# A change to a kernel

A Trainium2 kernel in Tile. Each change is traced through the code before it is run; then its result is given, and at the end why.

## The inputs

From the reference program:

~~~python
kernel_name = 'mk_flamingo_gated_d1_seqx_r2_0bf9e9'
~~~

The reference program's inputs, by name, type and shape:

~~~text
x: float32 [16, 256, 1024]
ctx_512: float32 [16, 256, 256]
g_xattn: float32 [1]
g_ffn: float32 [1]
L0_ffn_w_cls: float32 [64, 1024]
L0_ffn_bias: float32 [64]
L0_ffn_w_gate_up: float32 [32, 1024, 1024]
L0_ffn_w_down: float32 [32, 512, 1024]
~~~

## The kernel

This version passes the check below.

~~~python
import math
from contextlib import ExitStack
import concourse.bacc as bacc
import concourse.bass as bass
import concourse.tile as tile
from concourse import bass_utils, mybir
from concourse._compat import with_exitstack
F16 = mybir.dt.float16
F32 = mybir.dt.float32
I32 = mybir.dt.int32
AF = mybir.ActivationFunctionType
ALU = mybir.AluOpType
AX = mybir.AxisListType
PSUM = bass.MemoryType.PSUM
DRAM = bass.MemoryType.DRAM
P = 128
B, S, H = 16, 256, 1024
CT = 256
QH, KV, D, G = 32, 8, 32, 4
T = B * S
NT = T // P
E, Z, TOPK = 32, 32, 8
NE = E + Z
I = 512
CAP = 512
NB = CAP // P
HC = H // P
IC = I // P
ROW = H + E
WS = 64.0
SIZES = (128, 160, 192, 256, 320, 384, 448, 512)
EPS = 1e-5
TUNE = dict(hint=0, pc={n: (3, 3, 2, 0) if n > 256 else (2, 2, 2, 0) for n in SIZES}, hi=(), lo=(), r=(0, 0), q=(1, 1), x=0)
@with_exitstack
def block_kernel(ctx, tc, x, ctxv, g_xattn, g_ffn, w_cls, bias, w_gu, w_dn, out, nb=B, moe=True, ne=E):
    nc = tc.nc
    xf = x.rearrange("b s h -> (b s) h")
    cp = ctx.enter_context(tc.tile_pool(name="cp", bufs=1))
    dp = ctx.enter_context(tc.tile_pool(name="dp", bufs=1, space=DRAM))
    sp = ctx.enter_context(tc.tile_pool(name="shared", bufs=1))
    stg = [sp.tile([P, 4096], F32, name=f"stg{i}") for i in range(3)]
    wg = [sp.tile([P, 8192], F16, name=f"wg{i}") for i in range(3)]
    wd = [sp.tile([P, 8192], F16, name=f"wd{i}") for i in range(2)]
    xb = [sp.tile([P, 8192], F16, name=f"xb{i}") for i in range(2)]
    actx = ExitStack()
    atp = actx.enter_context(tc.tile_pool(name="atp", bufs=1))
    xg = dp.tile([T + P, ROW], F32, name="xg")
    cum = dp.tile([E * NT, P], F32, name="cum")
    ones_h = atp.tile([P, P], F16, name="ones_h")
    nc.gpsimd.memset(ones_h, 1.0)
    tri = atp.tile([P, P], F16, name="tri")
    nc.gpsimd.affine_select(tri, ones_h, pattern=[[1, P]], compare_op=ALU.is_ge,
                            fill=0.0, base=0, channel_multiplier=-1)
    ident = atp.tile([P, P], F16, name="ident")
    nc.gpsimd.affine_select(ident, tri, pattern=[[-1, P]], compare_op=ALU.is_ge,
                            fill=0.0, base=0, channel_multiplier=1)
    bias_b = atp.tile([P, NE], F32, name="bias_b")
    nc.sync.dma_start(bias_b, bias.rearrange("(o n) -> o n", o=1).to_broadcast([P, NE]))
    tg = cp.tile([P, 2], F32, name="tg")
    nc.sync.dma_start(tg[:, 0:1], g_xattn.rearrange("(o n) -> o n", o=1).to_broadcast([P, 1]))
    nc.sync.dma_start(tg[:, 1:2], g_ffn.rearrange("(o n) -> o n", o=1).to_broadcast([P, 1]))
    nc.scalar.activation(tg, tg, AF.Tanh)
    gscale = cp.tile([P, 1], F32, name="gscale")
    nc.vector.tensor_scalar_mul(gscale, tg[:, 1:2], 1.5 / WS)
    incl = cp.tile([P, NT + 1, E], F32, name="incl")
    nc.vector.memset(incl[:, 0], 0.0)
    bcol = atp.tile([E, B + 1], F32, name="bcol")
    nc.vector.memset(bcol[:, 0:1], 0.0)
    sloti = cp.tile([P, NB], I32, name="sloti")
    nc.gpsimd.iota(sloti, pattern=[[P, NB]], base=0, channel_multiplier=1)
    slot = cp.tile([P, NB], F32, name="slot")
    nc.vector.tensor_copy(slot, sloti)
    erowi = cp.tile([P, E], I32, name="erowi")
    nc.gpsimd.iota(erowi, pattern=[[NT, E]], base=0, channel_multiplier=0)
    erow = cp.tile([P, E], F32, name="erow")
    nc.vector.tensor_copy(erow, erowi)
    wch = atp.tile([P, HC, NE], F16, name="wch")
    wcl = atp.tile([P, HC, NE], F16, name="wcl")
    with tc.tile_pool(name="wp", bufs=1) as wp:
        wc = wp.tile([NE, H], F32, name="wc")
        nc.sync.dma_start(wc, w_cls)
        h16 = wp.tile([NE, H], F16, name="h16")
        nc.scalar.mul(h16, wc, WS)
        l16 = wp.tile([NE, H], F16, name="l16")
        nc.vector.scalar_tensor_tensor(l16, wc, WS, h16, op0=ALU.mult, op1=ALU.subtract)
        nc.sync.dma_start_transpose(wch, h16)
        nc.sync.dma_start_transpose(wcl, l16)
        zt = wp.tile([P, ROW], F32, name="zt")
        nc.vector.memset(zt, 0.0)
        nc.sync.dma_start(xg[T:, :], zt)
        zf = wp.tile([P, H], F32, name="zf")
        nc.gpsimd.memset(zf, 0.0)
        nc.sync.dma_start(out[T:, :], zf)
    p2 = actx.enter_context(tc.tile_pool(name="p2", bufs=2))
    p3 = actx.enter_context(tc.tile_pool(name="p3", bufs=3))
    ps_s = actx.enter_context(tc.tile_pool(name="ps_s", bufs=2, space=PSUM))
    ps_t = actx.enter_context(tc.tile_pool(name="ps_t", bufs=2, space=PSUM))
    ps_o = actx.enter_context(tc.tile_pool(name="ps_o", bufs=1, space=PSUM))
    ps_m = actx.enter_context(tc.tile_pool(name="ps_m", bufs=1, space=PSUM))
    qsrcs = [stg[0].bitcast(F16)[:, i * 4096 : i * 4096 + 4096].rearrange("p (h c) -> p h c", h=QH) for i in range(2)]
    ksrcs = [stg[1].bitcast(F16)[:, i * 2048 : i * 2048 + 2048].rearrange("p (j k c) -> p j k c", j=2, k=KV)
             for i in range(2)]
    cts = [stg[1][:, 2048 + i * 512 : 2560 + i * 512].rearrange("p (j k d) -> p j k d", j=2, k=KV) for i in range(2)]
    xns = [stg[1][:, 3072:], stg[2][:, 3072:]]
    pfs = [stg[2][:, i * 1024 : i * 1024 + 1024].rearrange("p (g s) -> p g s", g=G) for i in range(3)]
    qTs = [w.rearrange("p (h s) -> p h s", h=QH) for w in wg]
    quarters = [w[:, i * 2048 : i * 2048 + 2048] for w in wd for i in range(4)]
    phs = [quarters[i].rearrange("p (k g s) -> p k g s", k=2, g=G) for i in (0, 1, 4)]
    pls = [quarters[i].rearrange("p (k g s) -> p k g s", k=2, g=G) for i in (2, 3, 5)]
    kT2 = atp.tile([P, KV, S], F16, name="kT2")
    kTs = [quarters[6].rearrange("p (k s) -> p k s", k=KV), quarters[7].rearrange("p (k s) -> p k s", k=KV), kT2]
    xts = [w.bitcast(F32)[:, i * 2048 : i * 2048 + 2048].rearrange("p (j h) -> p j h", j=2) for w in xb for i in range(2)]
    vs = []
    for i in range(3):
        vv = atp.tile([P, 2, KV, 2, D + 1], F16, name=f"vv{i}")
        nc.gpsimd.memset(vv[:, :, :, 0, D : D + 1], 1.0)
        nc.gpsimd.memset(vv[:, :, :, 1, D : D + 1], 0.0)
        vs.append(vv)
    for i in range(2):
        nc.gpsimd.memset(ksrcs[i][:, :, :, 96:128], 0.0)
        nc.gpsimd.memset(ksrcs[i][:, :, :, 96:97], 1.0)
        nc.gpsimd.memset(qsrcs[i][:, :, 96:128], 0.0)
    mhalf = atp.tile([P, 2], F32, name="mhalf")
    nc.gpsimd.memset(mhalf, -0.5)
    def split_lo(eng, lo, full, hi):
        eng.tensor_sub(lo, full, hi)
    def ln_stats(xt, tagp):
        st = p3.tile([P, 2, 2, 6], F32, tag=tagp + "st", name="st")
        mv = p3.tile([P, 2, 2], F32, tag=tagp + "mv", name="mv")
        for j in range(2):
            for c in range(2):
                nc.vector.bn_stats(st[:, j, c, :], xt[:, j, c * 512 : c * 512 + 512])
            nc.vector.bn_aggr(mv[:, j, :], st[:, j])
        v = p3.tile([P, 2], F32, tag=tagp + "v", name="v")
        nc.vector.tensor_scalar_add(v, mv[:, :, 1], EPS)
        y = p3.tile([P, 2], F32, tag=tagp + "y", name="y")
        nc.gpsimd.tensor_tensor(y, v, mhalf, op=ALU.pow)
        yield
        yield
        t = p3.tile([P, 2], F32, tag=tagp + "t", name="t")
        nc.vector.scalar_tensor_tensor(t, y, -0.5, y, op0=ALU.mult, op1=ALU.mult)
        nc.vector.tensor_mul(t, t, v)
        nc.vector.scalar_tensor_tensor(y, t, 1.5, y, op0=ALU.add, op1=ALU.mult)
        nm = p3.tile([P, 2], F32, tag=tagp + "m", name="nm")
        nc.vector.scalar_tensor_tensor(nm, mv[:, :, 0], -1.0, y, op0=ALU.mult, op1=ALU.mult)
        return y, nm
    HI_DVE, LO_DVE = TUNE["hi"], TUNE["lo"]
    LO_ROUTE, LO_Q, ADD_X = [[nc.vector, nc.gpsimd][i] for i in TUNE["r"]], [[nc.vector, nc.gpsimd][i] for i in TUNE["q"]], [nc.vector, nc.gpsimd][TUNE["x"]]
    ISQ = 1.0 / math.sqrt(D)
    state = {}
    def stage_load(b):
        xt = xts[b % 4]
        nc.sync.dma_start(xt, x[b].rearrange("(j p) h -> p j h", p=P))
        ct = cts[b % 2]
        nc.sync.dma_start(ct.rearrange("p j k d -> p j (k d)"), ctxv[b].rearrange("(j p) c -> p j c", p=P))
        ks = ksrcs[b % 2]
        vv = vs[b % 3]
        kT = kTs[b % 3]
        qT = qTs[b % 3]
        state[b] = dict(xt=xt, vv=vv, kT=kT, qT=qT)
        yield
        nc.scalar.copy(vv[:, :, :, 0, :D], ct)
        nc.vector.tensor_sub(vv[:, :, :, 1, :D], ct, vv[:, :, :, 0, :D])
        nc.vector.tensor_copy(ks[:, :, :, 0:32], vv[:, :, :, 0, :D])
        nc.vector.tensor_copy(ks[:, :, :, 32:64], vv[:, :, :, 0, :D])
        nc.vector.tensor_copy(ks[:, :, :, 64:96], vv[:, :, :, 1, :D])
        for j in range(2):
            nc.sync.dma_start_transpose(kT[:, :, j * P : j * P + P], ks[:, j].rearrange("p k c -> p (k c)"))
        yield
        r, nm = yield from ln_stats(xt, "a")
        yield
        for j in range(2):
            xn = xns[j].rearrange("p (h d) -> p h d", h=QH)
            nc.scalar.activation(xns[j], xt[:, j], AF.Identity,
                                 bias=nm[:, j : j + 1], scale=r[:, j : j + 1])
            qs = qsrcs[j]
            nc.scalar.copy(qs[:, :, 0:32], xn)
            nc.vector.tensor_copy(qs[:, :, 64:96], qs[:, :, 0:32])
            split_lo(LO_Q[j], qs[:, :, 32:64], xn, qs[:, :, 0:32])
            for c in range(4):
                nc.sync.dma_start_transpose(qT[:, c * 8 : c * 8 + 8, j * P : j * P + P],
                                            qs[:, c * 8 : c * 8 + 8, :].rearrange("p h c -> p (h c)"))
            yield
            yield
    def stage_max(b):
        s = state[b]
        qT, kT = s["qT"], s["kT"]
        for q in range(2):
            rm = p2.tile([P, 2, 16], F32, tag="rm", name="rm")
            for h2 in range(8):
                for j in range(2):
                    sc = ps_s.tile([P, 2, S], F32, tag="sc", name="sc")
                    for u in range(2):
                        h = 16 * q + 2 * h2 + u
                        nc.tensor.matmul(sc[:, u, :], qT[:96, h, j * P : j * P + P], kT[:96, h // G, :],
                                         start=True, stop=True)
                    nc.vector.reduce_max(rm[:, j, 2 * h2 : 2 * h2 + 2], sc, axis=AX.X)
                if h2 < 7:
                    yield
            rmh = p2.tile([P, 2, 16], F16, tag="rmh", name="rmh")
            nc.vector.tensor_scalar_mul(rmh, rm, -1.0)
            rmT = ps_m.tile([16, 2, P], F16, tag="m", name="rmT")
            for j in range(2):
                nc.tensor.transpose(rmT[:, j, :], rmh[:, j, :], ident)
            rmS = p2.tile([16, 2, P], F16, tag="rmS", name="rmS")
            nc.vector.tensor_copy(rmS, rmT)
            nc.sync.dma_start(qT[96:97, 16 * q : 16 * q + 16, :], rmS.rearrange("h j s -> h (j s)"))
            yield
    def stage_soft(b):
        s = state[b]
        qT, kT, vv, xt = s["qT"], s["kT"], s["vv"], s["xt"]
        def probs(c, ph, pl):
            for k in range(2):
                st = ps_t.tile([P, G, S], F32, tag="st", name="st")
                for u in range(2):
                    nc.tensor.matmul(st[:, 2 * u : 2 * u + 2, :], kT[:97, c, k * P : k * P + P],
                                     qT[:97, c * G + 2 * u : c * G + 2 * u + 2, :], start=True, stop=True)
                pf = pfs[(16 * b + 2 * c + k) % 3]
                nc.scalar.activation(pf, st, AF.Exp, scale=ISQ)
                i = 2 * c + k
                if i in HI_DVE:
                    nc.vector.tensor_copy(ph[:, k], pf)
                else:
                    nc.scalar.activation(ph[:, k], st, AF.Exp, scale=ISQ)
                split_lo(nc.vector if i in LO_DVE else nc.gpsimd, pl[:, k], pf, ph[:, k])
                if k == 0:
                    yield
        def values(c, ph, pl):
            o = ps_o.tile([P, 2, G, D + 1], F32, tag="o", name="o")
            for j in range(2):
                for g in range(G):
                    n = 0
                    for a, w in ((ph, 0), (ph, 1), (pl, 0)):
                        for k in range(2):
                            nc.tensor.matmul(o[:, j, g, :], a[:, k, g, j * P : j * P + P], vv[:, k, c, w, :],
                                             start=n == 0, stop=n == 5)
                            n += 1
            rc = p3.tile([P, 2, G], F32, tag="rc", name="rc")
            nc.vector.reciprocal(rc, o[:, :, :, D])
            nc.vector.tensor_scalar_mul(rc, rc, tg[:, 0:1])
            t1 = p2.tile([P, 2, G, D], F32, tag="t1", name="t1")
            nc.vector.tensor_mul(t1, o[:, :, :, :D], rc.unsqueeze(3).to_broadcast([P, 2, G, D]))
            cs = slice(c * P, c * P + P)
            ADD_X.tensor_add(xt[:, :, cs], xt[:, :, cs], t1.rearrange("p j g d -> p j (g d)"))
        prev = None
        for c in range(KV):
            ph, pl = phs[(KV * b + c) % 3], pls[(KV * b + c) % 3]
            yield from probs(c, ph, pl)
            if prev:
                values(c - 1, *prev)
            prev = ph, pl
            yield
        values(KV - 1, *prev)
        nc.sync.dma_start(out[b * S : b * S + S, :].rearrange("(j p) h -> p j h", p=P), xt)
    def stage_route(b):
        x1 = state[b]["xt"]
        r2, nm2 = yield from ln_stats(x1, "b")
        yield
        rws, hTs = [], []
        for j in range(2):
            xn = p3.tile([P, H], F32, tag="xh", name="xn2")
            nc.scalar.activation(xn, x1[:, j], AF.Identity, bias=nm2[:, j : j + 1], scale=r2[:, j : j + 1])
            rw = p2.tile([P, ROW], F32, tag="row", name="row")
            row = rw.bitcast(F16)
            nc.scalar.copy(row[:, :H], xn)
            split_lo(LO_ROUTE[j], row[:, H : 2 * H], xn, row[:, :H])
            hT = p3.tile([P, 2 * HC, P], F16, tag="xh", name="hT")
            for u in range(2):
                nc.sync.dma_start_transpose(hT[:, u * HC : u * HC + HC, :], row[:, u * H : u * H + H])
            rws.append(rw)
            hTs.append(hT)
            yield
        yield
        yield
        lg = ps_m.tile([P, 2, NE], F32, tag="m", name="lg")
        for j in range(2):
            n = 0
            for c in range(HC):
                for u, w in ((0, wch), (0, wcl), (1, wch)):
                    nc.tensor.matmul(lg[:, j], hTs[j][:, u * HC + c], w[:, c, :], start=n == 0, stop=n == 3 * HC - 1)
                    n += 1
        yield
        mx = p2.tile([P, 2], F32, tag="mx", name="mx")
        nc.vector.reduce_max(mx, lg, axis=AX.X)
        nc.vector.tensor_scalar_mul(mx, mx, -1.0 / WS)
        sc = p2.tile([P, 2, NE], F32, tag="scr", name="scr", bufs=1)
        se = p2.tile([P, 2], F32, tag="se", name="se")
        for j in range(2):
            nc.scalar.activation(sc[:, j], lg[:, j], AF.Exp, bias=mx[:, j : j + 1], scale=1.0 / WS,
                                 accum_out=se[:, j : j + 1])
        yield
        nc.vector.reciprocal(se, se)
        nc.vector.tensor_mul(sc, sc, se.unsqueeze(2).to_broadcast([P, 2, NE]))
        zz = p2.tile([P, 2, NE], F32, tag="zz", name="zz", bufs=1)
        nc.vector.tensor_add(zz, sc, bias_b.unsqueeze(1).to_broadcast([P, 2, NE]))
        m8 = p2.tile([P, 2, 8], F32, tag="m8", name="m8")
        zr = p2.tile([P, 2, NE], F32, tag="zr", name="zr", bufs=1)
        for j in range(2):
            nc.vector.max(m8[:, j], zz[:, j])
            nc.vector.match_replace(zr[:, j], m8[:, j], zz[:, j], -3e38)
        mk = p2.tile([P, 2, NE], F16, tag="mk", name="mk", bufs=1)
        nc.vector.tensor_tensor(mk, zr, zz, op=ALU.not_equal)
        cT = ps_m.tile([E, 2, P], F32, tag="m", name="cT")
        nc.tensor.matmul(cT[:, 0], mk[:, 0, :E], tri, start=True, stop=True)
        nc.tensor.matmul(cT[:, 1], mk[:, 0, :E], ones_h, start=True, stop=False)
        nc.tensor.matmul(cT[:, 1], mk[:, 1, :E], tri, start=False, stop=True)
        cS = p2.tile([E, 2, P], F32, tag="cS", name="cS", bufs=1)
        nc.vector.tensor_scalar_add(cS, cT, bcol[:, b : b + 1])
        nc.vector.tensor_copy(bcol[:, b + 1 : b + 2], cS[:, 1, P - 1 : P])
        nc.sync.dma_start(cum.rearrange("(e j) p -> e j p", j=NT)[:, 2 * b : 2 * b + 2, :], cS)
        tt = ps_m.tile([P, 2, E], F32, tag="m", name="tt")
        nc.tensor.matmul(tt[:, 0], ones_h, mk[:, 0, :E], start=True, stop=True)
        for j in range(2):
            nc.tensor.matmul(tt[:, 1], ones_h, mk[:, j, :E], start=j == 0, stop=j == 1)
        nc.vector.tensor_add(incl[:, 2 * b + 1 : 2 * b + 3, :], tt,
                             incl[:, 2 * b : 2 * b + 1, :].to_broadcast([P, 2, E]))
        yield
        nc.vector.tensor_mul(sc, sc, mk)
        sm = p2.tile([P, 2, 2], F32, tag="sm", name="sm")
        nc.vector.reduce_sum(sm, sc.rearrange("p j (a e) -> p j a e", a=2), axis=AX.X)
        f = p2.tile([P, 2], F32, tag="f", name="f")
        nc.vector.scalar_tensor_tensor(f, sm[:, :, 0], 1e-20, sm[:, :, 1], op0=ALU.add, op1=ALU.add)
        nc.vector.reciprocal(f, f)
        g = p2.tile([P, 2], F32, tag="gz", name="g")
        nc.vector.scalar_tensor_tensor(g, sm[:, :, 1], 1.5, f, op0=ALU.mult, op1=ALU.mult)
        nc.vector.tensor_scalar_mul(f, f, gscale)
        nc.vector.scalar_tensor_tensor(f, g, 1.0, f, op0=ALU.add, op1=ALU.mult)
        for j in range(2):
            t = 2 * b + j
            nc.vector.tensor_scalar_mul(rws[j][:, H:], sc[:, j, :E], f[:, j : j + 1])
            nc.sync.dma_start(xg[t * P : t * P + P, :], rws[j])
        yield
    ex = {}
    def load(e, q):
        if q < 2:
            t = stg[q].rearrange("p (c a f) -> p c a f", c=HC, a=2)
            for a in range(2):
                nc.sync.dma_start(t[:, :, a, :], w_gu[e].rearrange("(c p) f -> p c f", p=P)[
                    :, :, a * I + q * 256 : a * I + q * 256 + 256])
        else:
            nc.sync.dma_start(stg[2].rearrange("p (c h) -> p c h", c=IC),
                              w_dn[e].rearrange("(c p) h -> p c h", p=P))
    def convert(e):
        for q in range(3):
            w = wd[e % 2] if q == 2 else wg[(1 + 2 * e + q) % 3]
            ex.setdefault(e, {}).setdefault("w", []).append(w)
            for k in range(4):
                src = stg[q][:, k * 1024 : k * 1024 + 1024]
                h = w[:, k * 1024 : k * 1024 + 1024]
                l = w[:, 4096 + k * 1024 : 5120 + k * 1024]
                nc.scalar.mul(h, src, WS)
                nc.vector.scalar_tensor_tensor(l, src, WS, h, op0=ALU.mult, op1=ALU.subtract)
                if k == 3 and e + 1 < ne:
                    load(e + 1, q)
                yield
    for b in range(-2, nb + 1):
        work = []
        if 0 <= b < nb:
            work.append(stage_soft(b))
        if 0 <= b + 1 < nb:
            work.append(stage_max(b + 1))
        if 0 <= b + 2 < nb:
            work.append(stage_load(b + 2))
        if 0 <= b - 1 < nb:
            work.append(stage_route(b - 1))
        if moe and b == nb:
            load(0, 2)
            work.append(convert(0))
        while work:
            work = [w for w in work if next(w, 1) is None]
        if moe and b == nb - 3:
            load(0, 0)
            load(0, 1)
    actx.close()
    if not moe:
        return
    rp = ctx.enter_context(tc.tile_pool(name="rpool", bufs=3))
    ap = ctx.enter_context(tc.tile_pool(name="apool", bufs=1))
    tp = ctx.enter_context(tc.tile_pool(name="tpool", bufs=2))
    ps_g = ctx.enter_context(tc.tile_pool(name="ps_g", bufs=2, space=PSUM))
    ps_y = ctx.enter_context(tc.tile_pool(name="ps_y", bufs=2, space=PSUM))
    ctx.enter_context(tc.manual_schedule())
    jt = cp.tile([P, NB, E], F32, name="jt")
    ridx = cp.tile([P, NB, E], I32, name="ridx")
    def locate(e0, e1):
        es = slice(e0, e1)
        for bk in range(NB):
            cmp = tp.tile([P, NT, e1 - e0], F16, tag="cg", name="cmp")
            nc.vector.tensor_scalar(cmp, incl[:, 1:, es], slot[:, bk : bk + 1], None, op0=ALU.is_le)
            nc.vector.reduce_sum(jt[:, bk, es], cmp.rearrange("p j e -> p e j"), axis=AX.X)
        nc.vector.tensor_scalar_min(jt[:, :, es], jt[:, :, es], float(NT - 1))
        nc.vector.tensor_add(ridx[:, :, es], jt[:, :, es], erow[:, es].unsqueeze(1).to_broadcast([P, NB, e1 - e0]))
    nbf = cp.tile([1, 2, E], F32, name="nbf")
    nbi = cp.tile([1, 2, E], I32, name="nbi")
    def sizes():
        for i, steps in enumerate((range(P, CAP, P), SIZES[:-1])):
            k = len(steps)
            lim = tp.tile([1, k], F32, tag="tk", name="lim")
            for n, v in enumerate(steps):
                nc.gpsimd.memset(lim[:, n : n + 1], float(v))
            gt = tp.tile([1, E, k], F32, tag="cg", name="gt")
            nc.vector.tensor_tensor(gt, incl[0:1, NT].unsqueeze(2).to_broadcast([1, E, k]),
                                    lim.unsqueeze(1).to_broadcast([1, E, k]), op=ALU.is_gt)
            nc.vector.reduce_sum(nbf[:, i], gt, axis=AX.X)
        nc.vector.tensor_copy(nbi, nbf)
    ET = mybir.EngineType
    ENGINES = (ET.PE, ET.Activation, ET.DVE, ET.Pool, ET.SP)
    FETCHERS = (ET.Pool, ET.SP)
    def reg(e, i, engines, n):
        return nc.values_load(nbi[0:1, i, e : e + 1], engines=engines, min_val=0, max_val=n - 1)
    def index(v, engines):
        return {k: v for k in engines}
    def seek(e):
        cg = tp.tile([P, NB, P], F32, tag="cg", name="cg")
        for bk in range(NB):
            nc.gpsimd.indirect_dma_start(
                out=cg[:, bk], out_offset=None, in_=cum,
                in_offset=bass.IndirectOffsetOnAxis(ap=ridx[:, bk, e : e + 1], axis=0),
                bounds_check=E * NT - 1, oob_is_err=False)
        ex.setdefault(e, {})["cg"] = cg
    def find(e):
        cg = ex[e]["cg"]
        nc.vector.tensor_tensor(cg, cg, slot.unsqueeze(2).to_broadcast([P, NB, P]), op=ALU.is_le)
        tk = tp.tile([P, NB], F32, tag="tk", name="tk")
        nc.vector.reduce_sum(tk, cg, axis=AX.X)
        nc.vector.scalar_tensor_tensor(tk, jt[:, :, e], float(P), tk, op0=ALU.mult, op1=ALU.add)
        pd = tp.tile([P, NB], F32, tag="pd", name="pd")
        nc.vector.tensor_scalar(pd, tk, float(T), slot[:, 0:1], op0=ALU.is_ge, op1=ALU.mult)
        ti = tp.tile([P, NB], I32, tag="ti", name="ti", bufs=4)
        nc.vector.tensor_add(ti, tk, pd)
        ex[e]["ti"] = ti
    def fetch(e):
        s = ex[e]
        xT = xb[e % 2].rearrange("p (c t) -> p c t", c=2 * HC)
        sw = tp.tile([P, NB], F32, tag="sw", name="sw", bufs=3)
        s.update(xT=xT, sw=sw)
        for arm in tc.Switch(index(reg(e, 0, FETCHERS, NB), FETCHERS), NB):
            gs = []
            for bk in range(arm + 1):
                g = rp.tile([P, ROW], F32, tag="g", name="g")
                nc.gpsimd.indirect_dma_start(
                    out=g, out_offset=None, in_=xg,
                    in_offset=bass.IndirectOffsetOnAxis(ap=s["ti"][:, bk : bk + 1], axis=0),
                    bounds_check=T + P - 1, oob_is_err=False)
                gh = g.bitcast(F16)
                for u in range(2):
                    nc.sync.dma_start_transpose(xT[:, u * HC : u * HC + HC, bk * P : bk * P + P],
                                                gh[:, u * H : u * H + H])
                gs.append(g)
                if bk >= 1:
                    nc.gpsimd.tensor_copy(sw[:, bk - 1 : bk], gs[bk - 1][:, H + e : H + e + 1])
            nc.gpsimd.tensor_copy(sw[:, arm : arm + 1], gs[arm][:, H + e : H + e + 1])
    def down(e, bk, M):
        s = ex[e]
        dh = s["w"][2][:, :4096].rearrange("p (c h) -> p c h", c=IC)
        dl = s["w"][2][:, 4096:].rearrange("p (c h) -> p c h", c=IC)
        bs = slice(bk * P, bk * P + M)
        y = ps_y.tile([P, 2, 512], F32, tag="y", name="y")
        m = 0
        for c in range(IC):
            for a, w in ((ah, dh), (ah, dl), (al, dh)):
                for hf in range(2):
                    nc.tensor.matmul(y[:M, hf], a[:, c, bs], w[:, c, hf * 512 : hf * 512 + 512],
                                     start=m == 0, stop=m == 3 * IC - 1)
                m += 1
        ys = tp.tile([P, H], F32, tag="ys", name="ys")
        nc.scalar.activation(ys[:M, :512], y[:M, 0], AF.Copy, scale=s["sw"][:M, bk : bk + 1])
        nc.vector.tensor_scalar_mul(ys[:M, 512:], y[:M, 1], s["sw"][:M, bk : bk + 1])
        nc.gpsimd.indirect_dma_start(
            out=out, out_offset=bass.IndirectOffsetOnAxis(ap=s["ti"][:M, bk : bk + 1], axis=0),
            in_=ys[:M], in_offset=None, compute_op=ALU.add)
    ah = ap.tile([P, IC, CAP], F16, name="ah")
    al = ap.tile([P, IC, CAP], F16, name="al")
    def expert(e, N, side):
        s = ex[e]
        xT = s["xT"]
        wh = [w[:, :4096].rearrange("p (c a f) -> p c a f", c=HC, a=2) for w in s["w"][:2]]
        wl = [w[:, 4096:].rearrange("p (c a f) -> p c a f", c=HC, a=2) for w in s["w"][:2]]
        for j in range(IC):
            gu = []
            for a in range(2):
                g = ps_g.tile([P, CAP], F32, tag=f"g{a}", name="g")
                fs = slice((j % 2) * P, (j % 2) * P + P)
                m = 0
                for c in range(HC):
                    for w, u in ((wh, 0), (wh, 1), (wl, 0)):
                        nc.tensor.matmul(g[:, :N], w[j // 2][:, c, a, fs], xT[:, u * HC + c, :N],
                                         start=m == 0, stop=m == 3 * HC - 1)
                        m += 1
                gu.append(g)
            sl = tp.tile([P, CAP], F32, tag="sl", name="sl")
            nc.scalar.activation(sl[:, :N], gu[0][:, :N], AF.Silu, scale=1.0 / WS)
            nc.vector.scalar_tensor_tensor(sl[:, :N], gu[1][:, :N], 1.0 / WS, sl[:, :N], op0=ALU.mult, op1=ALU.mult)
            nc.vector.tensor_copy(ah[:, j, :N], sl[:, :N])
            split_lo(nc.vector, al[:, j, :N], sl[:, :N], ah[:, j, :N])
            for _ in range(TUNE["pc"][N][j]):
                next(side, None)
        for bk in range(1, (N + P - 1) // P):
            down(e, bk, min(P, N - bk * P))
            next(side, None)
        for _ in side:
            pass
    locate(0, 1)
    seek(0)
    sizes()
    find(0)
    fetch(0)
    locate(1, 2)
    seek(1)
    find(1)
    fetch(1)
    locate(2, E)
    seek(2)
    find(2)
    seek(3)
    ex[0]["na"] = reg(0, 1, ENGINES, len(SIZES))
    for e in range(ne):
        if e + 1 < ne:
            ex[e + 1]["na"] = reg(e + 1, 1, ENGINES, len(SIZES))
        for arm in tc.Switch(index(ex[e]["na"], ENGINES), len(SIZES), hint=f"size{e}" if e and TUNE["hint"] else None):
            if e + 1 < ne:
                ex.setdefault(e + 1, {}).pop("w", None)
            expert(e, SIZES[arm], convert(e + 1) if e + 1 < ne else iter(()))
        if e + 2 < ne:
            fetch(e + 2)
        if e + 1 < ne and TUNE["hint"]:
            tc.switch_hint(index(ex[e + 1]["na"], ENGINES), len(SIZES), f"size{e + 1}")
        down(e, 0, P)
        if e + 3 < ne:
            find(e + 3)
        if e + 4 < ne:
            seek(e + 4)
        del ex[e]
def kernel(x, ctx_512, g_xattn, g_ffn, L0_ffn_w_cls, L0_ffn_bias, L0_ffn_w_gate_up, L0_ffn_w_down, nb=B, moe=True, ne=E):
    arrays = {
        "x": x, "ctx_512": ctx_512, "g_xattn": g_xattn, "g_ffn": g_ffn, "w_cls": L0_ffn_w_cls,
        "bias": L0_ffn_bias, "w_gate_up": L0_ffn_w_gate_up, "w_down": L0_ffn_w_down,
    }
    nc = bacc.Bacc("TRN2", target_bir_lowering=False, num_devices=1)
    ap = {k: nc.dram_tensor(k, v.shape, F32, kind="ExternalInput").ap() for k, v in arrays.items()}
    out = nc.dram_tensor("out", (T + P, H), F32, kind="ExternalOutput").ap()
    with tile.TileContext(nc) as tc:
        block_kernel(tc, ap["x"], ap["ctx_512"], ap["g_xattn"], ap["g_ffn"], ap["w_cls"], ap["bias"],
                     ap["w_gate_up"], ap["w_down"], out, nb=nb, moe=moe, ne=ne)
    res = bass_utils.run_bass_kernel_spmd(nc, [arrays], core_ids=[0])
    return res.results[0]["out"][:T].reshape(B, S, H)
~~~

## The check

Each version is built for the chip and then run in the instruction-level simulator with its race detector on. The run must end, and the outputs must be finite and agree with the reference within bounds. A version can fail by a data race, a semaphore race, a deadlock, NaN or inf, wrong values, a read of memory that it has not written, or a refusal by the build. The simulator fills memory that was never written with NaN and refuses most reads of bytes that still belong to an earlier tile. Tile gives a tile its slot at its first write; tiles of one tag take their slots in the order in which the code first writes them, while other ready work may be reordered; a deadlock over slots is found when the kernel is built.

## Change 1, to the kernel above

~~~diff
--- before.py
+++ after.py
@@ -30,7 +30,7 @@
 WS = 64.0
 SIZES = (128, 160, 192, 256, 320, 384, 448, 512)
 EPS = 1e-5
-TUNE = dict(hint=0, pc={n: (3, 3, 2, 0) if n > 256 else (2, 2, 2, 0) for n in SIZES}, hi=(), lo=(), r=(0, 0), q=(1, 1), x=0)
+TUNE = dict(hint=0, pc=(2, 2, 2, 0), c0=2, post=2, hi=(), lo=(), r=(0, 0), q=(1, 1), x=0)
 @with_exitstack
 def block_kernel(ctx, tc, x, ctxv, g_xattn, g_ffn, w_cls, bias, w_gu, w_dn, out, nb=B, moe=True, ne=E):
     nc = tc.nc
@@ -450,19 +450,21 @@
                 if bk >= 1:
                     nc.gpsimd.tensor_copy(sw[:, bk - 1 : bk], gs[bk - 1][:, H + e : H + e + 1])
             nc.gpsimd.tensor_copy(sw[:, arm : arm + 1], gs[arm][:, H + e : H + e + 1])
-    def down(e, bk, M):
+    def down(e, bk, M, cs=range(IC)):
         s = ex[e]
         dh = s["w"][2][:, :4096].rearrange("p (c h) -> p c h", c=IC)
         dl = s["w"][2][:, 4096:].rearrange("p (c h) -> p c h", c=IC)
         bs = slice(bk * P, bk * P + M)
-        y = ps_y.tile([P, 2, 512], F32, tag="y", name="y")
-        m = 0
-        for c in range(IC):
-            for a, w in ((ah, dh), (ah, dl), (al, dh)):
+        if 0 in cs:
+            s["y"] = ps_y.tile([P, 2, 512], F32, tag="y", name="y")
+        y = s["y"]
+        for c in cs:
+            for i, (a, w) in enumerate(((ah, dh), (ah, dl), (al, dh))):
                 for hf in range(2):
                     nc.tensor.matmul(y[:M, hf], a[:, c, bs], w[:, c, hf * 512 : hf * 512 + 512],
-                                     start=m == 0, stop=m == 3 * IC - 1)
-                m += 1
+                                     start=c == 0 and i == 0, stop=c == IC - 1 and i == 2)
+        if IC - 1 not in cs:
+            return
         ys = tp.tile([P, H], F32, tag="ys", name="ys")
         nc.scalar.activation(ys[:M, :512], y[:M, 0], AF.Copy, scale=s["sw"][:M, bk : bk + 1])
         nc.vector.tensor_scalar_mul(ys[:M, 512:], y[:M, 1], s["sw"][:M, bk : bk + 1])
@@ -493,13 +495,11 @@
             nc.vector.scalar_tensor_tensor(sl[:, :N], gu[1][:, :N], 1.0 / WS, sl[:, :N], op0=ALU.mult, op1=ALU.mult)
             nc.vector.tensor_copy(ah[:, j, :N], sl[:, :N])
             split_lo(nc.vector, al[:, j, :N], sl[:, :N], ah[:, j, :N])
-            for _ in range(TUNE["pc"][N][j]):
+            for _ in range(TUNE["pc"][j]):
                 next(side, None)
         for bk in range(1, (N + P - 1) // P):
             down(e, bk, min(P, N - bk * P))
-            next(side, None)
-        for _ in side:
-            pass
+        down(e, 0, P, range(TUNE["c0"]))
     locate(0, 1)
     seek(0)
     sizes()
@@ -520,12 +520,17 @@
         for arm in tc.Switch(index(ex[e]["na"], ENGINES), len(SIZES), hint=f"size{e}" if e and TUNE["hint"] else None):
             if e + 1 < ne:
                 ex.setdefault(e + 1, {}).pop("w", None)
-            expert(e, SIZES[arm], convert(e + 1) if e + 1 < ne else iter(()))
+            side = convert(e + 1) if e + 1 < ne else iter(())
+            expert(e, SIZES[arm], side)
         if e + 2 < ne:
             fetch(e + 2)
         if e + 1 < ne and TUNE["hint"]:
             tc.switch_hint(index(ex[e + 1]["na"], ENGINES), len(SIZES), f"size{e + 1}")
-        down(e, 0, P)
+        for i in range(TUNE["post"]):
+            next(side, None)
+        down(e, 0, P, range(TUNE["c0"], IC))
+        for _ in side:
+            pass
         if e + 3 < ne:
             find(e + 3)
         if e + 4 < ne:
~~~

### Trace

1. Hunks in order.
 - TUNE: `pc` becomes one tuple (2, 2, 2, 0), with new keys `c0=2` and `post=2`.
 - `down`: gains a chunk range `cs`. The PSUM tile (tag `y`, two banks, `ps_y` bufs=2) is kept in `s["y"]`, flags come from c and i, and it returns early when chunk 3 is absent.
 - `expert`: six `next(side)` calls, no drain of `side`, and a new last call `down(e, 0, P, range(2))`.
 - Main loop: `side` is kept past the Switch. Two steps follow `fetch`, then `down(e, 0, P, range(2, 4))`, then the drain.

2. Flags. For c=0, i=0 both hf matmuls carry start=True; for c=3, i=2 both carry stop=True. Full-range calls for bk ≥ 1 give the old sequence. hf 0 and hf 1 occupy [P, 512] F32 each, 2048 bytes, so one bank each. One start does not clear the other's bits. The split group is start at c=0, then c=1, then c=2, 3 with start False. That is right if all four chunks hit the same two banks.

3. Does `convert` stay in step across arms? Each arm builds its own generator and takes 2+2+2+0 = 6 steps: q0 k0..3, then q1 k0, k1. The count no longer depends on N, so every arm leaves the same progress, and the last arm's generator can continue for all of them. Had the old `pc[N]` stayed, arms above 256 would have done 8. The count is consistent.

4. The `w` list. `pop("w", None)` runs per arm, and the last arm leaves two entries. After the Switch, steps 7 and 8 are q1 k2, k3, with `load(e+2, 1)` at k3. The drain does q2 k0..3 and appends the third entry before expert e+1 reads `s["w"][2]`. In the last trip `iter(())` makes all of these empty. The list is complete.

5. Weight buffers, e=0. Expert 0 reads wg[1], wg[2] and wd[0]. convert(1) writes wg[(1+2+0)%3] = wg[0], then wg[1], then wd[1]. The wg[1] steps come after j=2, while j=0 and j=1 are the only readers of wg[1], so the overwrite follows its readers in program order and Tile adds the wait. For e=1 the readers are wg[0], wg[1], wd[1] and the writes are wg[2], wg[0], wd[0]. The write of wg[0] again follows j=1. At e=30 the reads start at (1+60)%3 = 1 and the writes are wg[0], wg[1], as for e=0. The remaining `down` at e reads wd[e%2], and the later q2 writes the other one.

6. `ah`/`al`. After the Switch, chunks 2 and 3 of columns 0..127 are read. Every arm writes at least N=128 columns of all four chunks, so the data exists. Expert e+1 rewrites `ah` only after that `down` in program order. Persistent tiles are the same object in all arms, so nothing is lost here.

7. `sw` and `ti`. `fetch(e+2)` now precedes the second half of `down(e, 0)`, as it preceded the whole of it before. `sw` has bufs=3, covering e, e+1, e+2; `ti` has bufs=4. `xb[e%2]` is read only by `expert`, already traced. Order here is kept.

8. The tile `y` across the Switch. `expert` is traced eight times, once per arm, and each trace executes `s["y"] = ps_y.tile(...)`. `ex[e]` is one Python dictionary, so after the Switch `s["y"]` names only the tile created in arm 7 (N=512). The matmuls for c=2, 3 and the ACT and DVE reads are emitted once, against that tile's address. At run time one arm executes. In arm 0, chunks 0 and 1 go to arm 0's own tile. Are the two tiles at the same banks?

9. Tiles of tag `y` before the bk=0 tile in an arm: N=128 none; 160, 192, 256 one; 320, 384 two; 448, 512 three. With two slots alternating and each arm starting from the same state, bk=0 gets s0, s1, s1, s1, s0, s0, s1, s1. Code after the Switch uses s1, which disagrees with N=128, 320 and 384.

10. If instead the rotation simply continues from arm to arm, the cumulative positions of the bk=0 tiles are 1, 3, 5, 7, 10, 13, 17, 21. The tenth (N=320) has the other parity. Either rotation gives at least one arm a mismatch. An allocator that always took the same slot for bk=0 would close the question, but no line pins it: the tile is neither allocated nor written before the Switch. The allocator's exact choice inside arms is not printed.

11. Effect of a mismatch, N=320 taken. c=0 and c=1 start and accumulate in one slot. c=2 and c=3, with start=False, go to the other. The Trainium skill's PSUM page says a matmul without the first flag adds where the bit is set and overwrites where clear. That slot held an earlier block's y, so its bits are set: on the chip the result is that old sum plus chunks 2 and 3, with chunks 0 and 1 lost. It is finite. `ys` is scaled and added into `out` for 128 tokens of the expert, an error of ordinary output size.

12. Waits at that place. The earlier readers of the other slot are ACT and DVE in the taken arm. The wait for arm 7's tile to get its slot sits in arm 7, which did not run. Whether a merge at the Switch end supplies that order is not visible, so a race is possible but less firm. A refusal of the build for a tile born in an arm and used outside it, or a stale-ownership refusal, is likewise possible and unshown.

13. Ranking. Conversion order, weights, `ah` and flags hold. The weak place is `s["y"]`, whose Python binding comes from the last traced arm while the hardware runs another. With arm-dependent counts of preceding `y` tiles, slot agreement in all arms is not secured. The forecast is finite wrong values, with a stale-tile refusal or a race next.

Verdict before the run: it gives wrong values (chance of passing: 23 in 100).

### Result

The version was refused by the build.

~~~text
AddressConflictError: PSUM address conflict at byte 12288: <flattened_from_branch:kernel_body:2:12288:16384> (collapsed span of a nested block) overlaps tile y_16602 [12288:16384); writes=['I-16704', 'I-16705', 'I-16706', 'I-16707', 'I-16708', 'I-16709', 'I-16710', 'I-16711', 'I-16712', 'I-16713', 'I-16714', 'I-16715', 'I-16603', 'I-16604', 'I-16605', 'I-16606', 'I-16607', 'I-16608', 'I-16609', 'I-16610', 'I-16611', 'I-16612', 'I-16613', 'I-16614'], release=['I-96832'], and both can be live at once: neither is done with these bytes (a tile released, other memory past its last access) before every write of the other, as ordered by dependencies, and they are not in branches that exclude each other (end(pred) does not precede start(v)). Other memory read before any write counts as live from the program start. To fix, place one of them at other bytes, or, unless one is memory allo
  line 547, in kernel: with tile.TileContext(nc) as tc:
~~~

## Trying a fix

Step 8 found it: `s["y"]` outlives its arm. The message's `y_16602` and the collapsed branch span both claim 12288:16384, one 4096-byte slot of `ps_y`, possibly live together. The bk=0 sum needs bytes reserved outside the arms, as `ah` has; PSUM is full, so each tag gets one slot.

~~~diff
--- before.py
+++ after.py
@@ -379,5 +379,5 @@
     tp = ctx.enter_context(tc.tile_pool(name="tpool", bufs=2))
     ps_g = ctx.enter_context(tc.tile_pool(name="ps_g", bufs=2, space=PSUM))
-    ps_y = ctx.enter_context(tc.tile_pool(name="ps_y", bufs=2, space=PSUM))
+    ps_y = ctx.enter_context(tc.tile_pool(name="ps_y", bufs=1, space=PSUM))
     ctx.enter_context(tc.manual_schedule())
     jt = cp.tile([P, NB, E], F32, name="jt")
@@ -456,7 +456,5 @@
         dl = s["w"][2][:, 4096:].rearrange("p (c h) -> p c h", c=IC)
         bs = slice(bk * P, bk * P + M)
-        if 0 in cs:
-            s["y"] = ps_y.tile([P, 2, 512], F32, tag="y", name="y")
-        y = s["y"]
+        y = ps_y.tile([P, 2, 512], F32, tag="y", name="y") if bk else y0
         for c in cs:
             for i, (a, w) in enumerate(((ah, dh), (ah, dl), (al, dh))):
@@ -474,4 +472,5 @@
     ah = ap.tile([P, IC, CAP], F16, name="ah")
     al = ap.tile([P, IC, CAP], F16, name="al")
+    y0 = ps_y.tile([P, 2, 512], F32, tag="y0", name="y0")
     def expert(e, N, side):
         s = ex[e]
~~~

Every arm and the code after the Switch now name one tile, `y0`, on bytes no arm-local tile shares. `ps_g` takes 8192 bytes and `y` plus `y0` 8192, filling 16 KiB exactly as before. Blocks bk ≥ 1 queue for one slot, whose readers come earlier in program order, so no deadlock is expected. The risk left is a hidden second fault in the conversion that now crosses the Switch. Chance of passing: 83 in 100.

The patched version passed the check.

The run confirms that the split sum builds and gives right values once both halves use `y0`; the patched version was not run on a chip. The patch cures the fault for the check and keeps the split. It gives up the two-slot rotation of tag `y`: blocks bk ≥ 1 now share one slot, so a block's first matmul waits for the previous block's readers. No other printed tile needs the same mending.

## Why change 1 failed

By the message's rule, two memories on the same bytes must not both be live unless dependencies order them or their branches exclude each other. A use after the Switch takes that exclusion away from a tile born in an arm. Before the change each `y` was created, summed and read within one call of `down`, wholly inside an arm or wholly outside, so no tile crossed the end.

On a chip. The build refuses this version, so no program exists and nothing reaches a chip.

The trace in hindsight. Step 8 reached the place. Step 12 even named a refusal of the build, but called it "likewise possible and unshown", and step 13 ranked wrong values first. It was assumed that the program would be built and that the slots would disagree at run time. The code pointed the other way: the arms create their `y` tiles in the same two slots, and one tile stays live beyond its arm, so the builder can meet a conflict over bytes before any value exists.

Step 7 says that `sw` and `ti` keep their order, which is right. Step 10's positions recount correctly. Its remark that a fixed slot "would close the question" holds only for whether the slots agree: the tiles of several arms would still be on the same bytes with one of them live beyond its arm, which is what the build refuses. The missing wait suspected in step 12 cannot arise in the patched version, where the one tile `y0` carries the dependencies.

To carry over. When a tile is used both inside the arms of a Switch and after its end, as in an accumulation that is split there, check that it is created before the Switch: one created in each arm and used afterwards is bound to the last traced arm only, and the build refuses it where it can be live over bytes that other arms also use.
